# A change to a kernel

A Trainium2 kernel in raw Bass for eight cores. Each change is traced through the code before it is run; then its result is given, and at the end why.

## The inputs

From the reference program:

~~~python
kernel_name = 'mk_seq_postln_d1_jaxref_1024_1b75bf'
~~~

The reference program's inputs, by name, type and shape, before any split over the cores:

~~~text
L0_attn_x: float32 [8, 2048, 1024]
L0_attn_wq_w: float32 [1024, 1024]
L0_attn_wq_b: float32 [1024]
L0_attn_wk_w: float32 [1024, 1024]
L0_attn_wk_b: float32 [1024]
L0_attn_wv_w: float32 [1024, 1024]
L0_attn_wv_b: float32 [1024]
L0_attn_wo_w: float32 [1024, 1024]
L0_attn_wo_b: float32 [1024]
L0_ffn_wqkv: float32 [2, 1024, 1536]
L0_ffn_q_scale: float32 [2, 64]
L0_ffn_k_scale: float32 [2, 64]
L0_ffn_wo: float32 [2, 512, 1024]
L0_ffn_ln_g: float32 [2, 1024]
L0_ffn_ln_b: float32 [2, 1024]
L0_ffn_w1: float32 [2, 1024, 5460]
L0_ffn_b1: float32 [2, 5460]
L0_ffn_w2: float32 [2, 2730, 1024]
L0_ffn_b2: float32 [2, 1024]
~~~

## The kernel

This version passes the check below. Parts that the changes do not touch are left out, as marked.

~~~python
import contextlib
import collections
import itertools
import numpy as np
import ml_dtypes
import concourse.bass as bass
import concourse.mybir as mybir
from concourse.bass_utils import run_bass_kernel_spmd
F32 = mybir.dt.float32
BF16 = mybir.dt.bfloat16
AF = mybir.ActivationFunctionType
ALU = mybir.AluOpType
AX = mybir.AxisListType
BF = ml_dtypes.bfloat16
D = 1024
T = 2048
NT = T // 128
NF = D // 128
NP = 8
HD = 64
GSCALE = HD ** -0.5
LP = 4
WIN = 512
NW = T // WIN
HID = 2730
HIDP = 2816
NHC = HIDP // 128
QK_SCALE = 8.0
GOFF = 60.0
LOFF = 36.0
MASKED = -30000.0
SHUF_SWAP = [i ^ 1 for i in range(32)]
def _pair_perm():
    pp = np.empty(HD, np.int64)
    pp[0::2] = np.arange(32)
    pp[1::2] = np.arange(32) + 32
    return pp
def host_constants():
# ... lines 39 to 48 left out
    c["g_cos"] = np.tile(cos64, (2, 1)).astype(np.float32)
    c["g_sin"] = np.tile(sin64, (2, 1)).astype(np.float32)
# ... lines 51 to 57 left out
    def inter(even, odd):
        out = np.empty((64, T))
        out[0::2] = even; out[1::2] = odd
        return np.tile(out, (2, 1)).astype(np.float32)
# ... lines 62 to 70 left out
    ones2 = np.zeros((128, 128), np.float32)
# ... lines 72 to 75 left out
def prep_weights(inp):
# ... lines 77 to 79 left out
    def rows(a, k):
        m = a.shape[1]
        return np.ascontiguousarray(a.reshape(k, 128, m).transpose(1, 0, 2).reshape(128, k * m))
    def spread(v):
        return np.ascontiguousarray(np.broadcast_to(np.asarray(v).reshape(1, -1), (128, np.asarray(v).size)))
    wq = np.asarray(inp["L0_attn_wq_w"])[:, gperm]
    wk = np.asarray(inp["L0_attn_wk_w"])[:, gperm]
    wv = np.asarray(inp["L0_attn_wv_w"])
# ... lines 88 to 98 left out
    for l in range(2):
# ... lines 100 to 103 left out
        qs = np.tile(np.asarray(inp["L0_ffn_q_scale"][l])[perm], 2)
        ks = np.tile(np.asarray(inp["L0_ffn_k_scale"][l])[perm], 2)
# ... lines 106 to 123 left out
    def __init__(self):
        self.tr = self.qk = self.nk = self.mlp = self.w2 = None
        self.av, self.segs, self.done, self.ex = [], [], [], []
MM = {"V": 8, "K": 8, "Q": 8, "s": 1, "W": 8, "X": 8, "v": 8, "k": 8, "q": 8, "o": 4, "h": 8, "Y": 8}
PAIR_JOBS = [("K", 0), ("K", 1), ("s", 4), ("K", 2), ("s", 5), ("K", 3), ("s", 6), ("Q", 0), ("s", 7), ("Q", 1), ("s", 0),
             ("Q", 2), ("s", 1), ("Q", 3), ("s", 2), ("s", 3)]
LAYER_TILES = [[(4, 0, 0, 512)], [(5, 128, 0, 384), (7, 384, 384, 128)], [(6, 256, 0, 256), (1, 0, 256, 256)],
               [(3, 0, 0, 512)], [(2, 0, 0, 384), (0, 0, 384, 128)]]
def layer_units(w):
    if w > 0:
        return LAYER_TILES
    return [LAYER_TILES[0], LAYER_TILES[1], LAYER_TILES[2][:1]]
class Plan:
    def __init__(self):
        self.steps, self.jobs, self.units, self.chunks = [], [], [], []
        self.queue, self.open, self.pend = [], None, []
        self.later = collections.defaultdict(list)
        self.ended, self.banks = {}, []
        self.wide, self.turn = False, 0
        self.norms = []
        self.lns = []
        self.load()
        self.attention()
        self.layer(0)
        self.layer(1)
        self.index = {j: g for g, j in enumerate(self.jobs)}
    def bank(self, job):
        if self.wide:
            self.turn = (self.turn + 1) % 4
            return 4 + self.turn
        return 13 - max(6, self.banks[-1]) if self.banks else 6
    def now(self):
        return len(self.steps)
    def push(self, kind, l, a, b, ready=0):
        self.queue.append((ready, (kind, l, a, b)))
        self.queue.sort(key=lambda j: "ho".find(j[1][0]) % 3)
    def step(self, mm=0, qk=None, tr=None, mlp=None, w2=None, nk=None):
        s = Step()
        now = self.now()
        s.tr, s.qk, s.mlp, s.w2, s.nk = tr, qk, mlp, w2, nk
        while mm > 0:
            if self.open is None:
                i = next((i for i, (ready, _) in enumerate(self.queue) if ready <= now), None)
                if i is None or (len(s.done) > 1 and not self.wide):
                    break
                job = self.queue.pop(i)[1]
                self.open = [len(self.jobs), 0, MM[job[0]]]
                self.jobs.append(job)
                self.banks.append(self.bank(job))
            g, m0, end = self.open
            m1 = end if self.jobs[g][0] == "h" else min(end, m0 + mm)
            s.segs.append((g, m0, m1))
            mm -= 2 if self.jobs[g][0] == "h" else m1 - m0
            if m1 == end:
                s.done.append(g)
                self.open = None
            else:
                self.open[1] = m1
        if qk is not None:
            self.pend.append(qk)
        first = qk is not None and self.pend and self.units[self.pend[0]][2] and self.units[self.pend[0]][0] > 0
        while len(self.pend) > (3 if first else 2) or (qk is None and nk is None and self.pend and not s.av):
            s.av.append(self.pend.pop(0))
            first = False
        s.ex = self.later.pop(now, [])
        if self.lns and self.lns[0][0] <= now:
            _, l, t = self.lns[0]
            if t < 2 or ("h", l, t - 2, 0) in self.ended:
                self.lns.pop(0)
                s.ex.append(("L2", l + 1, t))
                self.push("h", l, t, 0, now + (3 if t < 12 else 2))
        self.steps.append(s)
        for g in s.done:
            self.ended[self.jobs[g]] = now
            self.follow(self.jobs[g], now)
        for u in s.av:
            if self.units[u][-1]:
                self.closed(self.units[u][0], now)
        return s
    def mm_left(self):
        return sum(2 if j[0] == "h" else MM[j[0]] for _, j in self.queue) + (self.open[2] - self.open[1] if self.open else 0)
    def follow(self, job, now):
        kind, l, a, b = job
        if kind == "s" and b == 3:
            self.later[now + 1].append(("G1", 0, a))
            self.later[now + 3].append(("G2", 0, a))
        elif kind == "W" and b == 1:
            self.later[now + 1].append(("L1", 0, a))
            self.later[now + 3].append(("L2", 0, a))
            self.push("X", 0, a, 0, now + 6)
        elif kind == "o" and b == 1:
            self.later[now + (4 if a < 12 else 3)].append(("L1", l + 1, a))
            self.lns.append((now + (6 if a < 12 else 5), l, a))
        elif kind in "kq":
            self.later[now + 1].append(("SQ", l, job))
            if kind == "q":
                self.norms.append((now + 2, l, a, b))
    def closed(self, n, now):
        kind, l, a, b = self.chunks[n]
        if kind == "g" and a == NP - 1:
            for t in range(4 * b, 4 * b + 4):
                for h in range(2):
                    self.push("W", 0, t, h, now + (8 if b < 3 else 4))
        elif kind == "l" and b == LP - 1 and a < NW - 1:
            for i in range(4):
                for h in range(2):
                    self.push("o", l, 4 * a + i, h, now + 3 + 4 * i)
    def load(self):
        for i in range(NT + 1):
            if i < NT:
                self.step(tr=i)
            if i > 0:
                self.push("V", 0, i - 1, 0)
                if i % 4 == 0:
                    self.push("K", 0, 0, i // 4 - 1)
                    self.push("Q", 0, 0, i // 4 - 1)
                    if i > 4:
                        self.push("s", 0, 0, 4 + i // 4 - 2)
                        self.push("s", 0, 0, i // 4 - 2)
            while self.queue:
                self.step(8)
        for t in range(4):
            self.push("V", 0, t, 1)
            if t < 2:
                self.push("s", 0, 0, 7 - 4 * t)
        while self.queue:
            self.step(8)
    def attention(self):
        for p in range(NP):
            if p < 4:
                for t in range(4 * p + 4, min(4 * p + 8, NT)):
                    self.push("V", 0, t, 1)
            if p < NP - 1:
                for kind, c in PAIR_JOBS:
                    self.push(kind, 0, p + 1, c)
            total = self.mm_left()
            given = 0
            for j in range(4):
                n = len(self.chunks)
                self.chunks.append(("g", 0, p, j))
                for kt in range(NT):
                    u = len(self.units)
                    self.units.append((n, kt, kt == 0, kt == NT - 1))
                    s = 16 * j + kt
                    if p < NP - 1:
                        want = min(total, -(-total * (s + 1) // 56))
                        self.step(want - given, qk=u)
                        given = want
                    else:
                        self.step(5, qk=u)
            assert p == NP - 1 or self.mm_left() == 0, (p, self.mm_left())
        while self.pend:
            self.step(8)
    def window_jobs(self, l, w):
        for c in range(LP):
            self.push("k", l, w, c)
            self.push("q", l, w, c)
            if c > 0 and c < 3:
                self.push("v", l, w, 2 * c - 2)
                self.push("v", l, w, 2 * c - 1)
    def norm(self, mm):
        if self.norms and self.norms[0][0] <= self.now():
            _, l, w, c = self.norms.pop(0)
            u = len(self.units)
            self.units.append((None, (l, w, c), False, False))
            self.later[self.now() + 1].append(("F", l, (w, c)))
            self.ended[("n", l, w, c)] = self.now()
            self.step(mm, nk=u)
    def layer(self, l):
        if l == 0:
            while any(j[0] == "W" for _, j in self.queue) or self.open:
                self.step(8)
        self.wide = True
        self.window_jobs(l, 0)
        for w in range(NW):
            if w + 1 < NW:
                self.window_jobs(l, w + 1)
            rest = LP * len(layer_units(w))
            for c in range(LP):
                n = len(self.chunks)
                self.chunks.append(("l", l, w, c))
                tiles = layer_units(w)
                for i in range(len(tiles)):
                    while not self.unit_ready(l, w, c):
                        if self.norms and self.norms[0][0] <= self.now():
                            self.norm(8)
                        else:
                            self.step(8)
                    self.wide = False
                    fill = max(4, -(-self.mm_left() // rest))
                    rest -= 1
                    self.norm(fill // 2)
                    u = len(self.units)
                    self.units.append((n, i, i == 0, i == len(tiles) - 1))
                    self.step(fill, qk=u)
        while self.queue or self.open or self.pend:
            self.step(8)
        for t in range(12, 16):
            for h in range(2):
                self.push("o", l, t, h)
        while self.queue or self.open:
            self.step(8)
        first = [(cc, b) for cc in range(3) for b in range(3)]
        for cc, b in first:
            self.step(mlp=(l, cc, b))
            if any(ready <= self.now() for ready, _ in self.queue):
                self.step(8)
        while self.later or self.lns or self.queue:
            self.step(8)
        rest = [(cc, 3) for cc in range(3)] + [(cc, b) for cc in range(3, NHC) for b in range(4)]
        for cc, b in rest:
            self.step(mlp=(l, cc, b))
        for t in range(NT):
            self.step(w2=(l, t))
            if l == 0 and t > 0:
                self.push("Y", l, t - 1, 0)
                self.step(8)
            if l == 1:
                self.later[self.now()].append(("L1", 3, t))
                self.later[self.now()].append(("L2", 3, t))
        if l == 0:
            self.push("Y", l, NT - 1, 0)
            self.step(8)
        while self.later:
            self.step()
    def unit_ready(self, l, w, c):
        need = ("n", l, w, c)
        if self.wide and self.open is not None or ("v", l, w, 3) not in self.ended:
            return False
        return need in self.ended and self.ended[need] + 2 < self.now()
class Sems:
    def __init__(self, nc, es):
        self.nc, self.es = nc, es
    def add(self, *names):
        for n in names:
            self.__setattr__(n, self.es.enter_context(self.nc.semaphore(n)))
# ... lines 360 to 362 left out
    def __init__(self):
        self.n = 0
    def up(self):
        self.n += 1
        return 1
def build_nc():
    nc = bass.Bass("TRN2", target_bir_lowering=False)
    X = nc.dram_tensor("x", [T, D], F32, kind="ExternalInput").ap()
    OUT = nc.dram_tensor("out", [T, D], F32, kind="ExternalOutput").ap()
    dins = {}
    def din(name, shape, dt=F32):
        dins[name] = nc.dram_tensor(name, list(shape), dt, kind="ExternalInput").ap()
# ... lines 375 to 387 left out
    spill_x2 = nc.dram_tensor("spill_x2", [T, D], F32, kind="Internal").ap()
    spill_x3 = nc.dram_tensor("spill_x3", [T, D], F32, kind="Internal").ap()
    spill_x1 = [nc.dram_tensor(f"spill_x1{l}", [T + 1, D], F32, kind="Internal").ap() for l in range(2)]
    plan = Plan()
    JOBS, INDEX, UNITS, CHUNKS, STEPS = plan.jobs, plan.index, plan.units, plan.chunks, plan.steps
    before, last, evicted, nv, ns = [], {}, [], 0, 0
    for g, job in enumerate(JOBS):
        before.append(last.get(plan.banks[g]))
        last[plan.banks[g]] = g
        if job[0] in "hY":
# ... lines 398 to 400 left out
            nv += 1
            evicted.append(("V", nv))
    lchunk = {c[1:]: n for n, c in enumerate(CHUNKS) if c[0] == "l"}
    NU = len(UNITS)
    units_of = [u for u, (n, i, f, z) in enumerate(UNITS) if f]
    sums_of = [u for u, (n, i, f, z) in enumerate(UNITS) if n is None]
    sum_unit = {UNITS[u][1]: u for u in sums_of}
    layer_u0 = [sum_unit[(l, 0, 0)] for l in range(2)]
    layer_u1 = [layer_u0[1], NU]
    valued = list(itertools.accumulate([0] + [int(n is not None) for n, i, f, z in UNITS]))
    wide_last = [[max(g for g, j in enumerate(JOBS) if j[1] == l and j[0] in "vkq" and plan.banks[g] == b)
                  for b in (4, 5)] for l in range(2)]
    mlp_order = [[st.mlp[1:] for st in STEPS if st.mlp is not None and st.mlp[0] == l] for l in range(2)]
    NM = len(mlp_order[0])
    def mlp_pair(i):
        if i < 9:
            return i % 3, i - 3 if i >= 3 else None
        p = (i - 9) % 4
        if i - 9 >= 4:
            return p, i - 4
        return p, 6 + p if p < 3 else None
# ... lines 422 to 424 left out
    with es:
        KB = 1024
        base = 3
        arena = es.enter_context(nc.sbuf_tensor("ARENA", [128, (207 - base) * KB // 4], F32)).ap()
        s = Sems(nc, es)
        m = Mem()
        def at(kb, elems, dt, p0=0, pn=128):
            size = 4 if dt == F32 else 2
            e0 = int((kb - base) * KB) // size
            return arena.bitcast(dt)[p0:p0 + pn, e0:e0 + elems]
        def small(name, cols, dt=F32):
            return es.enter_context(nc.sbuf_tensor(name, [128, cols], dt)).ap()
        ident = small("ident_s", 128, BF16)
        tri = small("tri_s", 512, BF16)
        ones2 = small("ones2_s", 128, BF16)
        bqk = small("bqk_s", 4 * NP)
# ... lines 441 to 453 left out
        PS = es.enter_context(nc.psum_tensor("PS", [128, 4096], F32)).ap()
        PSB = PS.bitcast(BF16)
        def bank(b, n=1):
            return PS[:, b * 512:(b + n) * 512]
        def bank16(b):
            return PSB[:, b * 1024:(b + 1) * 1024]
# ... lines 460 to 463 left out
        m.XIN = [at(83 + 4 * i, D, F32) for i in range(4)]
# ... lines 465 to 467 left out
        m.WV = [at(131 + 8 * i, NF * 512, BF16) for i in range(2)]
        m.WO = at(131, NF * D, BF16)
        m.COS, m.SIN = at(147, T, F32), at(155, T, F32)
        m.XR = [at(147 + 4 * i, D, F32) for i in range(4)]
        m.WQK = [at(163 + 4 * i, NF * 256, BF16) for i in range(2)]
        m.XB = [at(163 + 2 * i, D, BF16) for i in range(2)]
        m.BO = at(167, D, F32)
        m.TA = [at(171 + 4 * i, 512, F32) for i in range(2)]
        m.TB = [at(173 + 4 * i, 512, F32) for i in range(2)]
        m.SQ = [at(179 + i, 512, BF16) for i in range(2)]
        m.P = [at(181 + 2 * i, D, BF16) for i in range(3)]
        m.RAB = [at(187 + 4 * i, 1024, F32) for i in range(2)]
        m.RA = [at(187 + 4 * i, 512, F32) for i in range(2)]
        m.RB = [at(189 + 4 * i, 512, F32) for i in range(2)]
        m.R = [at(195 + 2 * i, 512, F32) for i in range(2)]
        m.BV = at(199, D, F32)
        m.LQK = at(35, NF * D, BF16)
        m.LV = at(51, NF * 512, BF16)
        m.LO = at(59, 4 * D, BF16)
        m.LNT = at(67, D, F32)
        m.kT = [[at(71 + 4 * w + c, 512, BF16) for c in range(LP)] for w in range(3)]
        m.vT = [[at(83 + 6 * w, 4 * 768, BF16)[:, i * 768:(i + 1) * 768] for i in range(4)] for w in range(3)]
        m.vall = at(83, 48 * 192, BF16).rearrange("p (b c) -> p b c", c=192)
        m.oT = [[at(101 + 4 * w + c, 512, BF16) for c in range(LP)] for w in range(2)]
        m.TR = [at(k, 512, F32) for k in (109, 111, 113, 123)]
        m.qT = [[at(115 + 4 * w + c, 512, BF16) for c in range(LP)] for w in range(2)]
        m.LB = at(125, D, F32)
        m.TAB = [at(k, 4 * 512, F32) for k in (59, 131, 139, 131)]
# ... lines 496 to 517 left out
        D_x = [s.D_x0, s.D_x1, s.D_x2, s.D_x3]
# ... lines 519 to 529 left out
        def exps(u):
            kind, l, a, b = CHUNKS[UNITS[u][0]]
            if valued[u] % 4 < 3:
                return m.P[valued[u] % 4]
            return P4[2 if kind == "l" else int(a >= 4)]
        def job_done(e, *job):
            e.wait_ge(s.T_pj, INDEX[job] + 1)
        def job_evicted(e, g):
            eng, n = evicted[g]
            if eng == "V":
                e.wait_ge(s.V_pj, n)
            else:
                e.wait_ge(s.S_pj, n)
        rope = {j: r for r, j in enumerate(j for j in JOBS if j[0] in "KQ")}
        rope_job = {r: j for j, r in rope.items()}
        def rope_index(p, idx):
            return rope[("Q", 0, p, idx) if idx < 4 else ("K", 0, p, idx - 4)]
        def lrope(l, w, r):
            return 32 * l + 8 * w + r
        def tab_ready(e, l, w):
            e.wait_ge(D_tab[w], 16 * ((2 * l + 1 + (w == 3)) if w % 2 else l + 1))
        def sums_used(e, n):
            if n < 32:
                e.wait_ge(s.P_ot, n + 1)
            else:
                e.wait_ge(s.V_ot, n - 31)
        def ln_index(stage, t):
            return 16 * stage + t
        def after_w2(e, l):
            e.wait_ge(s.T_w2, 16 * (l + 1))
        def sync_program(e):
            for i in range(2):
                e.dma_start(out=m.XIN[i], in_=X[i * 128:(i + 1) * 128, :]).then_inc(D_x[i], 16)
            e.dma_start(out=ident, in_=dins["ident"]).then_inc(s.D_c, 16)
            e.dma_start(out=tri, in_=dins["tri"]).then_inc(s.D_c, 16)
            e.dma_start(out=ones2, in_=dins["ones2"]).then_inc(s.D_c, 16)
            e.dma_start(out=bqk, in_=dins["bqk"]).then_inc(s.D_c, 16)
            for i in range(2, 4):
                e.dma_start(out=m.XIN[i], in_=X[i * 128:(i + 1) * 128, :]).then_inc(D_x[i], 16)
            e.dma_start(out=m.BV, in_=dins["bv"]).then_inc(s.D_bv, 16)
            for l in range(2):
                e.dma_start(out=sc[l], in_=dins[f"l{l}_sc"]).then_inc(s.D_sc, 16)
                e.dma_start(out=m.SR[l], in_=dins[f"l{l}_sr"]).then_inc(s.D_sc, 16)
            e.dma_start(out=m.COS, in_=dins["g_cos"]).then_inc(s.D_cs, 16)
            e.dma_start(out=m.SIN, in_=dins["g_sin"]).then_inc(s.D_cs, 16)
            for i in range(4, NT):
                e.wait_ge(s.V_xc, i - 3)
                e.dma_start(out=m.XIN[i % 4], in_=X[i * 128:(i + 1) * 128, :]).then_inc(D_x[i % 4], 16)
            for l in range(2):
                e.dma_start(out=spill_x1[l][0:1, 512:1024], in_=dins["zrow"]).then_inc(s.D_z, 16)
            e.wait_ge(s.T_av, 384)
            e.dma_start(out=m.TAB[0], in_=dins["xpos"][0]).then_inc(s.D_tab0, 16)
            job_done(e, "Q", 0, NP - 1, 3)
            e.dma_start(out=m.BO, in_=dins["bo"]).then_inc(s.D_bo, 16)
            e.wait_ge(s.V_rb, 64)
            for t in range(4):
                e.dma_start(out=m.XR[t], in_=X[t * 128:(t + 1) * 128, :]).then_inc(D_xr[t], 16)
            for t in range(NT):
                e.wait_ge(s.V_ln, ln_index(0, t) + 1)
                e.dma_start(out=spill_x2[t * 128:(t + 1) * 128, :], in_=m.XR[t % 4]).then_inc(D_st[t % 4], 16)
                if t + 4 < NT:
                    e.wait_ge(s.P_xb, t + 1)
                    e.wait_ge(D_st[t % 4], 16 * (t // 4 + 1))
                    e.dma_start(out=m.XR[t % 4], in_=X[(t + 4) * 128:(t + 5) * 128, :]).then_inc(D_xr[t % 4], 16)
            for l in range(2):
                sync_layer(e, l)
            for i in range(4):
                e.wait_ge(D_st[i], 16 * 12)
            for i in range(3):
                e.wait_ge(D_ms[i], 16 * (12 if i == 0 else 10))
# ... lines 600 to 664 left out
        def gpsimd_program(e):
            own, sq, xr, xb = Count(), Count(), Count(), Count()
            e.dma_start(out=m.WV[0], in_=dins["wv"][0]).then_inc(s.D_wv0, 16)
            e.dma_start(out=m.WQK[0], in_=dins["wqk"][0]).then_inc(s.D_qk0, 16)
            e.memset(m.Vall[:, :, 64:128], 1.0).then_inc(s.P_one, 1)
            e.dma_start(out=m.WV[1], in_=dins["wv"][1]).then_inc(s.D_wv1, 16)
            e.dma_start(out=m.WQK[1], in_=dins["wqk"][1]).then_inc(s.D_qk1, 16)
            normed = {}
            added = {}
            mtile = [0, 0]
            w1_next = [4, 4]
            for now, st in enumerate(STEPS):
                if st.qk is not None:
                    n, i = UNITS[st.qk][:2]
                    kind, l, a, b = CHUNKS[n]
                    if kind == "g" and b == 0 and i == 3:
                        gpsimd_weights(e, a)
                    if kind == "g" and a == NP - 1 and b == 0 and i == 6:
                        for t in range(4):
                            e.wait_ge(s.D_bo, 16)
                            e.wait_ge(D_xr[t], 16)
                            e.tensor_tensor(m.XR[t], m.XR[t], m.BO, ALU.add).then_inc(s.P_xr, xr.up())
                    if kind == "l" and b == 0 and i == 0 and a < NW - 1:
                        gpsimd_fold(e, l, a + 1)
                for g in st.done:
                    kind, l, a, b = JOBS[g]
                    if kind in "KQ":
                        r = rope[JOBS[g]]
                        dst = (m.KT if kind == "K" else m.QT)[a % 2][:, b * 512:(b + 1) * 512]
                        e.wait_ge(s.V_ra, r + 1)
                        e.wait_ge(s.V_rb, r + 1)
                        e.tensor_tensor(dst, m.TA[r % 2], m.TB[r % 2], ALU.add).then_inc(s.P_kq, 1)
                        if r >= 2:
                            k0, _, p0, c0 = rope_job[r - 2]
                            job_done(e, "s", 0, p0, c0 + (4 if k0 == "K" else 0))
                        e.wait_ge(s.P_kq, r + 1)
                        e.tensor_tensor(m.SQ[r % 2], dst, dst, ALU.mult).then_inc(s.P_sq, sq.up())
                    elif kind in "kq":
                        r = lrope(l, a, 2 * b + (kind == "q"))
                        tab = m.TAB[a][:, (1536 if kind == "k" else 512):(2048 if kind == "k" else 1024)]
                        e.wait_ge(s.V_ta, r + 1)
                        job_evicted(e, g)
                        e.wait_ge(s.P_tab, 8 * l + 2 * (a + 1))
                        if r >= 4:
                            e.wait_ge(s.V_kq, r - 3)
                        e.tensor_tensor(m.TR[r % 4], m.TB[r % 2], tab, ALU.mult).then_inc(s.P_own, own.up())
                        e.wait_ge(s.P_own, own.n)
                        e.tensor_tensor(m.TR[r % 4], m.TA[r % 2], m.TR[r % 4], ALU.add).then_inc(s.P_ab, 1)
                        if r % 32 == 7:
                            e.wait_ge(s.P_ab, r + 1)
                            e.dma_start(out=m.LO, in_=dins[f"l{l}_wo"]).then_inc(s.D_lo, 16)
                    elif kind == "W" and b == 1 and a == 15:
                        gpsimd_layer(e, 0)
                    if kind == "q" and a == NW - 1 and b == LP - 1:
                        for cc in range(4):
                            e.wait_ge(s.T_pj, g + 1)
# ... lines 721 to 783 left out
        def gpsimd_weights(e, p):
            if p + 2 < NP:
                job_done(e, "Q", 0, p, 3)
                e.dma_start(out=m.WQK[p % 2], in_=dins["wqk"][p + 2]).then_inc(D_qk[p % 2], 16)
            if p == 3:
                job_done(e, "V", 0, 15, 1)
                e.dma_start(out=m.WO, in_=dins["wo"]).then_inc(s.D_wo, 16)
            if p == 4:
                e.wait_ge(s.T_av, 256)
                e.dma_start(out=m.LQK, in_=dins["l0_wqk"]).then_inc(s.D_lw, 16)
                e.dma_start(out=m.LV, in_=dins["l0_wv"]).then_inc(s.D_lw, 16)
        def gpsimd_layer(e, l):
            if l == 0:
                job_done(e, "W", 0, 15, 1)
            else:
                after_w2(e, 0)
            gpsimd_fold(e, l, 0)
            e.memset(m.vall[:, :, 64:128], 1.0).then_inc(s.P_lone, 1)
        def gpsimd_fold(e, l, w):
            e.wait_ge(s.D_sc, 64)
            tab_ready(e, l, w)
            for k in (3, 1):
                tab = m.TAB[w][:, k * 512:(k + 1) * 512]
                e.tensor_scalar(tab, tab, sc[l][:, k:k + 1], None, ALU.mult).then_inc(s.P_tab, 1)
        def tensor_program(e):
            mtile = [0, 0]
            e.wait_ge(s.D_c, 64)
            for st in STEPS:
                if st.tr is not None:
                    i = st.tr
                    e.wait_ge(s.V_xc, i + 1)
                    if i >= 2:
                        e.wait_ge(s.S_xt, i - 1)
                    for c in range(NF):
                        k = e.transpose(bank16(i % 2)[:, c * 128:(c + 1) * 128], m.XC[i % 3][:, c * 128:(c + 1) * 128], ident)
                    k.then_inc(s.T_tr, 1)
                if st.qk is not None:
                    tensor_scores(e, st.qk)
                if st.nk is not None:
                    tensor_sums(e, st.nk)
                for g, m0, m1 in st.segs:
                    tensor_job(e, g, m0, m1)
                for u in st.av:
                    tensor_values(e, u)
                if st.mlp is not None:
                    l, cc, b = st.mlp
                    i = mtile[l]
                    mtile[l] += 1
                    tensor_hidden(e, l, i, cc, b)
                if st.w2 is not None:
                    tensor_output(e, *st.w2)
        def tensor_scores(e, u):
            n, i, first, final = UNITS[u]
            kind, l, a, b = CHUNKS[n]
            S = bank(2 * (u % 2), 2)
# ... lines 839 to 864 left out
        def masked(w, i):
            if i == 0 or (i == 2 and w == 0):
                return [(0, 0, 128)]
            if i in (1, 2):
                return [(0, 0, 128), (384, 0 if i == 1 else 256, 128)]
            return [(384, 256, 128)] if i == 3 else [(256, 256, 256)]
        def tensor_sums(e, u):
            l, w, c = UNITS[u][1]
            S = bank(2 * (u % 2), 2)
            r = lrope(l, w, 2 * c)
            e.wait_ge(s.S_exp, u - 1)
            if u in layer_u0 and l == 1:
                e.wait_ge(s.V_w2, 16)
            e.wait_ge(s.S_sq, r + 2)
            e.matmul(S[:, 0:512], ones2, m.SQL[r % 4], start=True, stop=True)
            e.matmul(S[:, 512:1024], ones2, m.SQL[r % 4 + 1], start=True, stop=True).then_inc(s.T_qk, 1)
        def tensor_values(e, u):
            n, i, first, final = UNITS[u]
            kind, l, a, b = CHUNKS[n]
            P = exps(u)
# ... lines 885 to 889 left out
            if kind == "g":
# ... lines 891 to 895 left out
                for h in range(2):
                    k = e.matmul(bank(4 + h), m.V[a][i][:, 64 * h:64 * h + 128], P[:, h * 512:(h + 1) * 512],
                                 start=first, stop=final)
                k.then_inc(s.T_av, 1)
            else:
                if first and b == 0:
                    job_evicted(e, INDEX[("v", l, a, 3)])
                    e.wait_ge(s.P_lone, l + 1)
                e.wait_ge(s.S_exp, u + 1)
                tiles = layer_units(a)[i]
                for j, (kt, q0, col, width) in enumerate(tiles):
# ... lines 907 to 912 left out
        def tensor_job(e, g, m0, m1):
# ... lines 914 to 930 left out
                                 start=c == 0, stop=c == 7)
            elif kind in "KQ":
                if m0 == 0:
                    e.wait_ge(s.S_xt, 4 * b + 4)
                    e.wait_ge(D_qk[a % 2], 16 * (a // 2 + 1))
                col = 128 if kind == "K" else 0
                for c in range(m0, m1):
                    k = e.matmul(out, m.WQK[a % 2][:, c * 256 + col:c * 256 + col + 128], m.XW[b][:, c, :],
                                 start=c == 0, stop=c == 7)
            elif kind == "s":
                r = rope_index(a, b)
                e.wait_ge(s.P_sq, r + 1)
                k = e.matmul(out, ones2, m.SQ[r % 2], start=True, stop=True)
            elif kind == "W":
                if m0 == 0:
                    e.wait_ge(s.P_ot, 28 + a // 4 + 1)
                    e.wait_ge(s.D_wo, 16)
                for c in range(m0, m1):
                    k = e.matmul(out, m.OT[c][:, a * 128:(a + 1) * 128], m.WO[:, c * D + b * 512:c * D + (b + 1) * 512],
# ... lines 950 to 1022 left out
        def vector_program(e):
# ... lines 1024 to 1027 left out
            e.memset(tiny, 1e-30).then_inc(s.V_cst, 1)
            e.memset(eps, 1e-5).then_inc(s.V_cst, 1)
            for now, st in enumerate(STEPS):
                if st.tr is not None:
                    i = st.tr
                    e.wait_ge(D_x[i % 4], 16 * (i // 4 + 1))
                    if i >= 3:
                        e.wait_ge(s.T_tr, i - 2)
                    e.tensor_copy(m.XC[i % 3], m.XIN[i % 4]).then_inc(s.V_xc, 1)
                for n in outs.pop(now, []):
                    kind, l, a, b = CHUNKS[n]
# ... lines 1039 to 1118 left out
        def vector_layer(e, l):
            if l == 0:
                job_done(e, "Q", 0, NP - 1, 3)
            else:
                e.wait_ge(s.T_g, NM)
            e.memset(m.XW[0][:, 4:8, 0:1], 0.0).then_inc(s.V_x0, 1)
        def vector_bound(e, l, own):
            e.wait_ge(s.D_sc, 64)
            for k in range(2):
                e.reduce_max(lm[:, k:k + 1], m.SR[l][:, 64 * k:64 * k + 64], axis=AX.X,
                             apply_absolute_value=True).then_inc(s.V_own, own.up())
            e.wait_ge(s.V_own, own.n)
            e.tensor_tensor(lbias[l], lm[:, 0:1], lm[:, 1:2], ALU.mult).then_inc(s.V_own, own.up())
            e.wait_ge(s.V_own, own.n)
            e.tensor_scalar(lbias[l], lbias[l], -1.02 * QK_SCALE, LOFF, ALU.mult, ALU.add).then_inc(s.V_lb, 1)
        def vector_mean(e, stage, t, own):
            k = ln_index(stage, t)
            st = stats[t % 4]
            if stage in (1, 2):
                e.wait_ge(D_sh[t % 4], 16 * (4 * (stage - 1) + t // 4 + 1))
                e.bn_stats(st[:, 6:12], m.XR[t % 4][:, 512:1024]).then_inc(s.V_own, own.up())
            e.wait_ge(s.V_own, own.n)
            if k >= 4:
                e.wait_ge(s.V_ln, k - 3)
            e.bn_aggr(mv[t % 4], st).then_inc(s.V_mv, 1)
# ... lines 1144 to 1235 left out
        def vector_final(e, l, w, c):
            e.wait_ge(s.S_ri, sums_of.index(sum_unit[(l, w, c)]) + 1)
            for i, dst in enumerate((m.kT[w % 3][c], m.qT[w % 2][c])):
                r = lrope(l, w, 2 * c + i)
                e.wait_ge(s.P_ab, r + 1)
                e.scalar_tensor_tensor(dst, m.RI[:, 512 * i:512 * i + 512], 1e12, m.TR[r % 4], ALU.min, ALU.mult).then_inc(s.V_kq, 1)
        def scalar_program(e):
# ... lines 1243 to 1247 left out
            for st in STEPS:
# ... lines 1249 to 1281 left out
                if st.nk is not None:
                    u = st.nk
                    l, w, c = UNITS[u][1]
                    r = lrope(l, w, 2 * c)
                    e.wait_ge(s.V_kq, r)
                    if l == 1 and r == 32:
                        job_done(e, "Y", 0, NT - 1, 0)
                    e.wait_ge(s.T_qk, u + 1)
                    e.activation(m.RI, bank(2 * (u % 2), 2), AF.Ln, bias=tiny).then_inc(s.S_exp, 1)
                    e.wait_ge(s.S_exp, u + 1)
                    e.activation(m.RI, m.RI, AF.Exp, scale=-0.5).then_inc(s.S_ri, 1)
# ... lines 1293 to 1386 left out
~~~

## The check

Each version is built for the chip and then run in the instruction-level simulator with its race detector on. The run must end, and the outputs must be finite and agree with the reference within bounds. A version can fail by a data race, a semaphore race, a deadlock, NaN or inf, wrong values, a read of memory that it has not written, or a refusal by the build. The simulator fills memory that was never written with NaN and refuses most reads of bytes that still belong to an earlier tile.

## Change 1, to the kernel above

~~~diff
--- before.py
+++ after.py
@@ -125,8 +125,8 @@
         self.tr = self.qk = self.nk = self.mlp = self.w2 = None
         self.av, self.segs, self.done, self.ex = [], [], [], []
 MM = {"V": 8, "K": 8, "Q": 8, "s": 1, "W": 8, "X": 8, "v": 8, "k": 8, "q": 8, "o": 4, "h": 8, "Y": 8}
-PAIR_JOBS = [("K", 0), ("K", 1), ("s", 4), ("K", 2), ("s", 5), ("K", 3), ("s", 6), ("Q", 0), ("s", 7), ("Q", 1), ("s", 0),
-             ("Q", 2), ("s", 1), ("Q", 3), ("s", 2), ("s", 3)]
+PAIR_JOBS = [("K", 0), ("K", 1), ("K", 2), ("s", 4), ("K", 3), ("s", 5), ("Q", 0), ("s", 6), ("Q", 1), ("s", 7),
+             ("Q", 2), ("s", 0), ("Q", 3), ("s", 1), ("s", 2), ("s", 3)]
 LAYER_TILES = [[(4, 0, 0, 512)], [(5, 128, 0, 384), (7, 384, 384, 128)], [(6, 256, 0, 256), (1, 0, 256, 256)],
                [(3, 0, 0, 512)], [(2, 0, 0, 384), (0, 0, 384, 128)]]
 def layer_units(w):
@@ -139,7 +139,9 @@
         self.queue, self.open, self.pend = [], None, []
         self.later = collections.defaultdict(list)
         self.ended, self.banks = {}, []
+        self.left = {}
         self.wide, self.turn = False, 0
+        self.begin = []
         self.norms = []
         self.lns = []
         self.load()
@@ -166,14 +168,17 @@
                 i = next((i for i, (ready, _) in enumerate(self.queue) if ready <= now), None)
                 if i is None or (len(s.done) > 1 and not self.wide):
                     break
-                job = self.queue.pop(i)[1]
+                job = self.queue[i][1]
+                if job[0] in "KQsV" and qk is not None and self.left.get(self.bank(job), -2) + 1 > now:
+                    break
+                self.queue.pop(i)
                 self.open = [len(self.jobs), 0, MM[job[0]]]
                 self.jobs.append(job)
                 self.banks.append(self.bank(job))
             g, m0, end = self.open
-            m1 = end if self.jobs[g][0] == "h" else min(end, m0 + mm)
+            m1 = end if self.jobs[g][0] in "hX" else min(end, m0 + mm)
             s.segs.append((g, m0, m1))
-            mm -= 2 if self.jobs[g][0] == "h" else m1 - m0
+            mm -= 2 if self.jobs[g][0] in "hX" else m1 - m0
             if m1 == end:
                 s.done.append(g)
                 self.open = None
@@ -195,13 +200,14 @@
         self.steps.append(s)
         for g in s.done:
             self.ended[self.jobs[g]] = now
+            self.left[self.banks[g]] = now + (2 if self.jobs[g][0] in "KQ" else 1)
             self.follow(self.jobs[g], now)
         for u in s.av:
             if self.units[u][-1]:
                 self.closed(self.units[u][0], now)
         return s
     def mm_left(self):
-        return sum(2 if j[0] == "h" else MM[j[0]] for _, j in self.queue) + (self.open[2] - self.open[1] if self.open else 0)
+        return sum(2 if j[0] in "hX" else MM[j[0]] for _, j in self.queue) + (self.open[2] - self.open[1] if self.open else 0)
     def follow(self, job, now):
         kind, l, a, b = job
         if kind == "s" and b == 3:
@@ -249,31 +255,38 @@
         while self.queue:
             self.step(8)
     def attention(self):
-        for p in range(NP):
+        for p in range(NP - 2):
             if p < 4:
                 for t in range(4 * p + 4, min(4 * p + 8, NT)):
                     self.push("V", 0, t, 1)
-            if p < NP - 1:
-                for kind, c in PAIR_JOBS:
-                    self.push(kind, 0, p + 1, c)
-            total = self.mm_left()
-            given = 0
-            for j in range(4):
+            for kind, c in PAIR_JOBS:
+                self.push(kind, 0, p + 1, c)
+            self.pairs([(p, j) for j in range(4)], 54, 3)
+        for kind, c in PAIR_JOBS:
+            self.push(kind, 0, NP - 1, c)
+        self.pairs([(6, 0), (6, 1)], 25, 4)
+        for p, j in ((7, 0), (7, 1), (6, 2), (7, 2), (6, 3), (7, 3)):
+            n = len(self.chunks)
+            self.chunks.append(("g", 0, p, j))
+            for kt in range(NT):
+                u = len(self.units)
+                self.units.append((n, kt, kt == 0, kt == NT - 1))
+                self.step(3, qk=u)
+        while self.pend:
+            self.step(8)
+    def pairs(self, chunks, steps, most):
+        total = self.mm_left()
+        given = 0
+        for s, ((p, j), kt) in enumerate(itertools.product(chunks, range(NT))):
+            if kt == 0:
                 n = len(self.chunks)
                 self.chunks.append(("g", 0, p, j))
-                for kt in range(NT):
-                    u = len(self.units)
-                    self.units.append((n, kt, kt == 0, kt == NT - 1))
-                    s = 16 * j + kt
-                    if p < NP - 1:
-                        want = min(total, -(-total * (s + 1) // 56))
-                        self.step(want - given, qk=u)
-                        given = want
-                    else:
-                        self.step(5, qk=u)
-            assert p == NP - 1 or self.mm_left() == 0, (p, self.mm_left())
-        while self.pend:
-            self.step(8)
+            u = len(self.units)
+            self.units.append((n, kt, kt == 0, kt == NT - 1))
+            want = min(total, -(-total * (s + 1) // steps))
+            self.step(min(most, want - given), qk=u)
+            given = total - self.mm_left()
+        assert self.mm_left() == 0, (chunks, self.mm_left())
     def window_jobs(self, l, w):
         for c in range(LP):
             self.push("k", l, w, c)
@@ -290,9 +303,7 @@
             self.ended[("n", l, w, c)] = self.now()
             self.step(mm, nk=u)
     def layer(self, l):
-        if l == 0:
-            while any(j[0] == "W" for _, j in self.queue) or self.open:
-                self.step(8)
+        self.begin.append(self.now())
         self.wide = True
         self.window_jobs(l, 0)
         for w in range(NW):
@@ -401,6 +412,7 @@
             nv += 1
             evicted.append(("V", nv))
     lchunk = {c[1:]: n for n, c in enumerate(CHUNKS) if c[0] == "l"}
+    gchunk = {c[2:]: n for n, c in enumerate(CHUNKS) if c[0] == "g"}
     NU = len(UNITS)
     units_of = [u for u, (n, i, f, z) in enumerate(UNITS) if f]
     sums_of = [u for u, (n, i, f, z) in enumerate(UNITS) if n is None]
@@ -408,7 +420,7 @@
     layer_u0 = [sum_unit[(l, 0, 0)] for l in range(2)]
     layer_u1 = [layer_u0[1], NU]
     valued = list(itertools.accumulate([0] + [int(n is not None) for n, i, f, z in UNITS]))
-    wide_last = [[max(g for g, j in enumerate(JOBS) if j[1] == l and j[0] in "vkq" and plan.banks[g] == b)
+    wide_last = [[max(g for g, j in enumerate(JOBS) if j[1] == l and j[0] in "vkqWX" and plan.banks[g] == b)
                   for b in (4, 5)] for l in range(2)]
     mlp_order = [[st.mlp[1:] for st in STEPS if st.mlp is not None and st.mlp[0] == l] for l in range(2)]
     NM = len(mlp_order[0])
@@ -474,7 +486,7 @@
         m.BO = at(167, D, F32)
         m.TA = [at(171 + 4 * i, 512, F32) for i in range(2)]
         m.TB = [at(173 + 4 * i, 512, F32) for i in range(2)]
-        m.SQ = [at(179 + i, 512, BF16) for i in range(2)]
+        m.SQ = [at(k, 512, BF16) for k in (179, 180, 205, 206)]
         m.P = [at(181 + 2 * i, D, BF16) for i in range(3)]
         m.RAB = [at(187 + 4 * i, 1024, F32) for i in range(2)]
         m.RA = [at(187 + 4 * i, 512, F32) for i in range(2)]
@@ -486,10 +498,9 @@
         m.LO = at(59, 4 * D, BF16)
         m.LNT = at(67, D, F32)
         m.kT = [[at(71 + 4 * w + c, 512, BF16) for c in range(LP)] for w in range(3)]
-        m.vT = [[at(83 + 6 * w, 4 * 768, BF16)[:, i * 768:(i + 1) * 768] for i in range(4)] for w in range(3)]
-        m.vall = at(83, 48 * 192, BF16).rearrange("p (b c) -> p b c", c=192)
-        m.oT = [[at(101 + 4 * w + c, 512, BF16) for c in range(LP)] for w in range(2)]
-        m.TR = [at(k, 512, F32) for k in (109, 111, 113, 123)]
+        m.vT = [[at(k, 768, BF16) for k in w] for w in ((83, 84.5, 87, 88.5), (91, 92.5, 95, 96.5), (99, 100.5, 109, 113))]
+        m.oT = [[at(k, 512, BF16) for k in w] for w in ((86, 90, 94, 98), (102, 105, 106, 203))]
+        m.TR = [at(k, 512, F32) for k in (103, 107, 111, 123)]
         m.qT = [[at(115 + 4 * w + c, 512, BF16) for c in range(LP)] for w in range(2)]
         m.LB = at(125, D, F32)
         m.TAB = [at(k, 4 * 512, F32) for k in (59, 131, 139, 131)]
@@ -558,23 +569,24 @@
         def after_w2(e, l):
             e.wait_ge(s.T_w2, 16 * (l + 1))
         def sync_program(e):
+            e.dma_start(out=ident, in_=dins["ident"]).then_inc(s.D_id, 16)
             for i in range(2):
                 e.dma_start(out=m.XIN[i], in_=X[i * 128:(i + 1) * 128, :]).then_inc(D_x[i], 16)
-            e.dma_start(out=ident, in_=dins["ident"]).then_inc(s.D_c, 16)
-            e.dma_start(out=tri, in_=dins["tri"]).then_inc(s.D_c, 16)
-            e.dma_start(out=ones2, in_=dins["ones2"]).then_inc(s.D_c, 16)
-            e.dma_start(out=bqk, in_=dins["bqk"]).then_inc(s.D_c, 16)
+            e.dma_start(out=m.BV, in_=dins["bv"]).then_inc(s.D_bv, 16)
             for i in range(2, 4):
                 e.dma_start(out=m.XIN[i], in_=X[i * 128:(i + 1) * 128, :]).then_inc(D_x[i], 16)
-            e.dma_start(out=m.BV, in_=dins["bv"]).then_inc(s.D_bv, 16)
+            for i in range(4, NT):
+                e.wait_ge(s.V_xc, i - 3)
+                e.dma_start(out=m.XIN[i % 4], in_=X[i * 128:(i + 1) * 128, :]).then_inc(D_x[i % 4], 16)
+                if i == 4:
+                    e.dma_start(out=ones2, in_=dins["ones2"]).then_inc(s.D_c, 16)
+                    e.dma_start(out=bqk, in_=dins["bqk"]).then_inc(s.D_c, 16)
+                    e.dma_start(out=tri, in_=dins["tri"]).then_inc(s.D_c, 16)
+                    e.dma_start(out=m.COS, in_=dins["g_cos"]).then_inc(s.D_cs, 16)
+                    e.dma_start(out=m.SIN, in_=dins["g_sin"]).then_inc(s.D_cs, 16)
             for l in range(2):
                 e.dma_start(out=sc[l], in_=dins[f"l{l}_sc"]).then_inc(s.D_sc, 16)
                 e.dma_start(out=m.SR[l], in_=dins[f"l{l}_sr"]).then_inc(s.D_sc, 16)
-            e.dma_start(out=m.COS, in_=dins["g_cos"]).then_inc(s.D_cs, 16)
-            e.dma_start(out=m.SIN, in_=dins["g_sin"]).then_inc(s.D_cs, 16)
-            for i in range(4, NT):
-                e.wait_ge(s.V_xc, i - 3)
-                e.dma_start(out=m.XIN[i % 4], in_=X[i * 128:(i + 1) * 128, :]).then_inc(D_x[i % 4], 16)
             for l in range(2):
                 e.dma_start(out=spill_x1[l][0:1, 512:1024], in_=dins["zrow"]).then_inc(s.D_z, 16)
             e.wait_ge(s.T_av, 384)
@@ -667,13 +679,20 @@
             e.dma_start(out=m.WV[0], in_=dins["wv"][0]).then_inc(s.D_wv0, 16)
             e.dma_start(out=m.WQK[0], in_=dins["wqk"][0]).then_inc(s.D_qk0, 16)
             e.memset(m.Vall[:, :, 64:128], 1.0).then_inc(s.P_one, 1)
-            e.dma_start(out=m.WV[1], in_=dins["wv"][1]).then_inc(s.D_wv1, 16)
-            e.dma_start(out=m.WQK[1], in_=dins["wqk"][1]).then_inc(s.D_qk1, 16)
             normed = {}
             added = {}
             mtile = [0, 0]
             w1_next = [4, 4]
             for now, st in enumerate(STEPS):
+                if now == plan.begin[0]:
+                    job_done(e, "W", 0, 11, 1)
+                    gpsimd_layer(e, 0)
+                if st.tr == 8:
+                    e.wait_ge(D_x[0], 48)
+                    e.dma_start(out=m.WV[1], in_=dins["wv"][1]).then_inc(s.D_wv1, 16)
+                if st.tr == 12:
+                    e.wait_ge(D_x[0], 64)
+                    e.dma_start(out=m.WQK[1], in_=dins["wqk"][1]).then_inc(s.D_qk1, 16)
                 if st.qk is not None:
                     n, i = UNITS[st.qk][:2]
                     kind, l, a, b = CHUNKS[n]
@@ -694,11 +713,11 @@
                         e.wait_ge(s.V_ra, r + 1)
                         e.wait_ge(s.V_rb, r + 1)
                         e.tensor_tensor(dst, m.TA[r % 2], m.TB[r % 2], ALU.add).then_inc(s.P_kq, 1)
-                        if r >= 2:
-                            k0, _, p0, c0 = rope_job[r - 2]
+                        if r >= 4:
+                            k0, _, p0, c0 = rope_job[r - 4]
                             job_done(e, "s", 0, p0, c0 + (4 if k0 == "K" else 0))
                         e.wait_ge(s.P_kq, r + 1)
-                        e.tensor_tensor(m.SQ[r % 2], dst, dst, ALU.mult).then_inc(s.P_sq, sq.up())
+                        e.tensor_tensor(m.SQ[r % 4], dst, dst, ALU.mult).then_inc(s.P_sq, sq.up())
                     elif kind in "kq":
                         r = lrope(l, a, 2 * b + (kind == "q"))
                         tab = m.TAB[a][:, (1536 if kind == "k" else 512):(2048 if kind == "k" else 1024)]
@@ -714,7 +733,9 @@
                             e.wait_ge(s.P_ab, r + 1)
                             e.dma_start(out=m.LO, in_=dins[f"l{l}_wo"]).then_inc(s.D_lo, 16)
                     elif kind == "W" and b == 1 and a == 15:
-                        gpsimd_layer(e, 0)
+                        job_done(e, "W", 0, 15, 1)
+                        for w in (1, 2):
+                            gpsimd_ones(e, w)
                     if kind == "q" and a == NW - 1 and b == LP - 1:
                         for cc in range(4):
                             e.wait_ge(s.T_pj, g + 1)
@@ -793,12 +814,14 @@
                 e.dma_start(out=m.LQK, in_=dins["l0_wqk"]).then_inc(s.D_lw, 16)
                 e.dma_start(out=m.LV, in_=dins["l0_wv"]).then_inc(s.D_lw, 16)
         def gpsimd_layer(e, l):
-            if l == 0:
-                job_done(e, "W", 0, 15, 1)
-            else:
+            if l == 1:
                 after_w2(e, 0)
             gpsimd_fold(e, l, 0)
-            e.memset(m.vall[:, :, 64:128], 1.0).then_inc(s.P_lone, 1)
+            for w in range(1 if l == 0 else 3):
+                gpsimd_ones(e, w)
+        def gpsimd_ones(e, w):
+            for i in range(4):
+                e.memset(m.vT[w][i].rearrange("p (q c) -> p q c", q=4)[:, :, 64:128], 1.0).then_inc(s.P_lone, 1)
         def gpsimd_fold(e, l, w):
             e.wait_ge(s.D_sc, 64)
             tab_ready(e, l, w)
@@ -807,7 +830,7 @@
                 e.tensor_scalar(tab, tab, sc[l][:, k:k + 1], None, ALU.mult).then_inc(s.P_tab, 1)
         def tensor_program(e):
             mtile = [0, 0]
-            e.wait_ge(s.D_c, 64)
+            e.wait_ge(s.D_id, 16)
             for st in STEPS:
                 if st.tr is not None:
                     i = st.tr
@@ -900,7 +923,7 @@
             else:
                 if first and b == 0:
                     job_evicted(e, INDEX[("v", l, a, 3)])
-                    e.wait_ge(s.P_lone, l + 1)
+                    e.wait_ge(s.P_lone, 12 * l + 4 * min(a + 1, 3))
                 e.wait_ge(s.S_exp, u + 1)
                 tiles = layer_units(a)[i]
                 for j, (kt, q0, col, width) in enumerate(tiles):
@@ -931,6 +954,8 @@
                                  start=c == 0, stop=c == 7)
             elif kind in "KQ":
                 if m0 == 0:
+                    if a == 0:
+                        e.wait_ge(s.D_c, 48)
                     e.wait_ge(s.S_xt, 4 * b + 4)
                     e.wait_ge(D_qk[a % 2], 16 * (a // 2 + 1))
                 col = 128 if kind == "K" else 0
@@ -940,10 +965,10 @@
             elif kind == "s":
                 r = rope_index(a, b)
                 e.wait_ge(s.P_sq, r + 1)
-                k = e.matmul(out, ones2, m.SQ[r % 2], start=True, stop=True)
+                k = e.matmul(out, ones2, m.SQ[r % 4], start=True, stop=True)
             elif kind == "W":
                 if m0 == 0:
-                    e.wait_ge(s.P_ot, 28 + a // 4 + 1)
+                    e.wait_ge(s.P_ot, gchunk[(NP - 1, a // 4)] + 1)
                     e.wait_ge(s.D_wo, 16)
                 for c in range(m0, m1):
                     k = e.matmul(out, m.OT[c][:, a * 128:(a + 1) * 128], m.WO[:, c * D + b * 512:c * D + (b + 1) * 512],
@@ -1028,8 +1053,7 @@
             e.memset(tiny, 1e-30).then_inc(s.V_cst, 1)
             e.memset(eps, 1e-5).then_inc(s.V_cst, 1)
             for now, st in enumerate(STEPS):
-                if st.tr is not None:
-                    i = st.tr
+                for i in ((0, 1, 2) if st.tr == 0 else () if st.tr is None or st.tr + 2 >= NT else (st.tr + 2,)):
                     e.wait_ge(D_x[i % 4], 16 * (i // 4 + 1))
                     if i >= 3:
                         e.wait_ge(s.T_tr, i - 2)
@@ -1284,7 +1308,9 @@
                     l, w, c = UNITS[u][1]
                     r = lrope(l, w, 2 * c)
                     e.wait_ge(s.V_kq, r)
-                    if l == 1 and r == 32:
+                    if r == 0:
+                        e.wait_ge(s.T_av, 512)
+                    if r == 32:
                         job_done(e, "Y", 0, NT - 1, 0)
                     e.wait_ge(s.T_qk, u + 1)
                     e.activation(m.RI, bank(2 * (u % 2), 2), AF.Ln, bias=tiny).then_inc(s.S_exp, 1)
~~~

### Trace

1. Hunks in order.
- `PAIR_JOBS`: the `s` jobs move later.
- `Plan`: `left` and `begin` are added; `step` gates K/Q/s/V by bank; an `X` job is issued whole at cost 2.
- `attention`/`pairs`: the last chunks become (6,0),(6,1),(7,0),(7,1),(6,2),(7,2),(6,3),(7,3).
- `layer`: the W drain is removed, so W/X may run in wide mode.
- `gchunk`; `wide_last` includes W and X.
- `m.SQ` gets four slots; `vT`, `oT` and `TR` move.
- `sync_program`: `D_id` is new, `D_c` totals 48, DMAs are reordered.
- gpsimd: `WV[1]`/`WQK[1]` loads are delayed; the layer start moves to `plan.begin[0]`; `gpsimd_ones` is new; `P_lone` counts 12 per layer.
- tensor: new waits on `D_id`, `D_c`, `gchunk`; the `s` matmul reads `SQ[r % 4]`.
- vector: `XC` copies run two tiles ahead.
- scalar: a wait on `T_av` 512.

2. Does the assertion `self.mm_left() == 0` hold in the tightest call, pairs([(6,0),(6,1)], 25, 4)? The total is 8·8+8 = 72 over 32 steps. K0 ends at step 2, K1 at 5, K2 at 7, s4 at 8. K3 shares K2's bank, where `left` = 9, so it starts at 10 and ends at 11. Then s5 at 12, Q0 14–15, s6 at 16, Q1 18–19, s7 at 20, Q2 22–23, s0 at 24, Q3 26–27, s1 at 28. s2 needs 29+1 <= now, so it runs at 30, and s3 in the other bank also at 30. The last step is 31, so the assertion holds with one step left. The other calls have at most 104 units over 64 steps at up to 3.

3. s3 of pair 7 ends at relative step 30, so `G1` falls at 31 and `G2` at 33, while the first scores of (7,0) are at 32. Could G2 wait behind work that needs it? Tensor at 33 needs only exponentials of older units for its score bank, and values issued there belong to the previous chunk. A G2 on vector can therefore be reached while scalar's exponential of the new unit waits. A scalar instruction queued at G2 would be another matter. The G1/G2 code is left out, so this remains a risk and not a finding.

4. SQ slots. For r >= 4 gpsimd waits for the `s` job of r-4. In pair order K0..K3,Q0..Q3, Q0 waits for s4, which precedes Q0 in `PAIR_JOBS`; Q1 waits for s5, ahead of Q0; Q3 waits for s7, ahead of Q2. K3 waits for the previous pair's Q3, whose s3 ended earlier. In the load phase r=4 (K2) waits for K0's s4, queued with tile group 8. Writer and reader both use r % 4, and `P_sq` r+1 orders the read. No cycle follows.

5. SQ bytes: `at(205,512,BF16)` and `at(206,...)` cover 205–207 KB. The arena is (207-3)·1024 bytes per partition with base 3, so the end is exactly 207 KB, in bounds. `BV` ends at 203 and `oT[1][3]` is 203–204. Other tenants are in left-out lines.

6. The moved layout: vT[0] is 83–86 and 87–90; vT[1] 91–94 and 95–98; vT[2] 99–102, 109–110.5, 113–114.5. oT is at 86, 90, 94, 98 and 102, 105, 106, 203, one KB each. TR is 103–105, 107–109, 111–113, 123–125; qT is 115–123. These sets are pairwise disjoint. The 0.5 KB offsets are element aligned.

7. Does the early layer start overwrite `OT`? Its address is left out, but each OT row holds 2048 bf16, 4 KB, with the last window in its fourth KB. The holes at 86, 90, 94, 98 fit eight rows from 83. On that layout vT[0] and TR[0..2] cover columns under 1536 only, and `job_done(e, "W", 0, 11, 1)` ends their reads. vT[2], which reaches into the fourth KB at 110 and 114, is set only after `job_done(e, "W", 0, 15, 1)`. This is consistent, though it is inferred.

8. Can gpsimd hang at `plan.begin[0]` waiting for W 11? (7,0) closes near relative step 18 and W starts near 26; three window groups take about 192 + 20 units, and 70 steps at 3 plus flush steps at 8 give about 226. W 11 thus ends about when the layer begins. Its predecessors' `XR` additions go by steps of earlier tiles; that code is left out, but tile 6 ends some twenty steps before tile 10 runs. No printed line closes a cycle.

9. W 12–15 sit in the queue ahead of window 0's jobs, because the flush closes (7,3) before `window_jobs(l, 0)`. They become ready four steps later, and `unit_ready` needs v 3 of window 0, which lies behind them. So W 15 ends before the first chunk, and before the fold of window 1 is reached. `wide_last` adds W and X for banks 4 and 5, which covers a last wide tenant of either kind.

10. `T_av` has 8·4·16 = 512 increments from the attention, so scalar's new wait can be met by the flush and orders `RI` after every values matmul of the attention. `kT` writes follow through `S_ri`. TR[3] at 123 is written after `V_ta`, which follows a k matmul; the Trainium skill's TensorE page says matmuls complete in program order, so older score reads are over.

11. `P_ot` for W now uses `gchunk[(7, a//4)]`: positions 26, 27, 29, 31, so the waits are 27, 28, 30, 32. These match the new chunk order. Thresholds 256 and 384 of `T_av` still mean pairs 0–3 and 0–5.

12. `P_lone`: layer 0 raises 4 and then 8; windows 0, 1, 2 wait for 4, 8, 12. Layer 1 raises 12 more and waits for 16, 20, 24. The memsets cover columns 64–127 of each 192, in tiles of 4·192 = 768 bf16.

13. Input side. At tr=0 vector copies tiles 0–2; at tr=j it copies j+2 into slot (j+2)%3 after `T_tr` j, which means transpose j-1 is done. At tr=13 it copies tile 15, the last. Tile 8's DMA waits for `V_xc` 5, reached at tr=2, so gpsimd's `D_x[0]` 48 is met; 64 needs tile 12 and `V_xc` 9, also early. Each `D_x` reload follows the copy of its slot, so increments do not mix.

14. `D_c` has three DMAs, 48 in total, awaited before the first K, and the full sum means all landed, as the Trainium skill's DMA page has it. `ident` has `D_id`. The `s.add` list is left out and the diff does not alter it, so whether `D_id` is declared there cannot be read. A left-out wait for `D_c` 64 would also hang; none is printed.

15. No printed line yields a race, a wrong count or an overlap. The riskiest new access is the early write of `vT[0]` and `TR` over finished attention data, closed by the wait for W 11. The remaining doubts are G2's late step and the undeclared-looking `D_id`. The forecast is a pass, with moderate confidence.

Verdict before the run: it passes the check (chance of passing: 64 in 100).

### Result

The version deadlocked.

~~~text
DeadlockException: Deadlock detected!
simulate(): machine quiescent with 5 timeline(s) still parked — deadlock:
  Core 0: PL waits for PE, PE waits for DVE, DVE waits for PL.
  Core 0: PL is stuck at I-1255 (EventSemaphore, just before kernel.py:765): T_pj (Sem151) is 177 and must be >= 178. PE I-6758 (Matmult, kernel.py:989) would add 1, but comes 9 instructions after I-6749, where PE is stuck; 238 more instructions would add to it.
  Core 0: PE is stuck at I-6749 (EventSemaphore, just before kernel.py:989): V_pj (Sem170) is 175 and must be >= 176. DVE I-17189 (TensorTensor, kernel.py:1232) would add 1, but comes 1 instruction after I-17188, where DVE is stuck; 192 more instructions would add to it.
  Core 0: DVE is stuck at I-17188 (EventSemaphore, just before kernel.py:1232): P_xr (Sem191) is 7 and must be >= 8. PL I-1258 (TensorTensor, kernel.py:770) would add 1, but comes 3 instructions after I-1255, where PL is stuck; 40 more instructions would add to it.
  Core 0: ACT is stuck at I-21209 (EventSemaphore, just before kernel.py:1293): T_qk (Sem152) is 485 and must be >= 486. PE I-6764 (Matmult, kernel.py:871) would add 1, but comes 15 instructions after I-6749, where PE is stuck; 202 more instructions would add to it.
  Core 0: SP is stuck at I-113 (EventSemaphore, just before kernel.py:605): P_xb (Sem192) is 3 and must be >= 4. PL I-1256 (TensorCopy, kernel.py:765) would add 1, but comes 1 instruction after I-1255, where PL is stuck; 12 more instructions would add to it.
~~~

## Trying a fix

PE waits for V_pj 176 before job 177, DVE for P_xr 8, PL for T_pj 178; ACT and SP only follow. The 160 jobs V, K, Q, s come first, then W of tiles 0-3 (160-167), X 0 (168), W of tiles 4-7 (169-176) and X 1 (177). So X 1 needs the bank of job 175, W(7,0), whose eviction needs XR of tile 7. PL adds that after copying tile 3 into XB, whose slot X 1 frees (likely, from left-out lines). The change's `self.step(3, qk=u)` slows W, so (7,1) closes and queues W 4-7 before X 1 is pushed. The sort in `push` keeps arrival order. X must go ahead of W once ready; the same order would put late X jobs behind W 12-15 and the window jobs. Mending the sort covers both and keeps the new pace.

~~~diff
--- before.py
+++ after.py
@@ -159,5 +159,5 @@
     def push(self, kind, l, a, b, ready=0):
         self.queue.append((ready, (kind, l, a, b)))
-        self.queue.sort(key=lambda j: "ho".find(j[1][0]) % 3)
+        self.queue.sort(key=lambda j: "hoX".find(j[1][0]) % 4)
     def step(self, mm=0, qk=None, tr=None, mlp=None, w2=None, nk=None):
         s = Step()
~~~

A ready X now precedes W and window jobs, and its six-step delay stays, so the XB copy is still planned first. X 1 comes long before W(7,0), which breaks the cycle; the tail with W 12-15 keeps the same spacing. No X is queued during `pairs`, so its assertion is untouched. The first fault may hide one in the early layer start or in wide banks 4 and 5, whose waits are left out. A pass is more likely than not. Chance of passing: 69 in 100.

The patched version deadlocked.

~~~text
DeadlockException: Deadlock detected!
simulate(): machine quiescent with 5 timeline(s) still parked — deadlock:
  Core 0: PL waits for an instruction of its own.
  Core 0: PL is stuck at I-1421 (EventSemaphore, just before kernel.py:729): P_tab (Sem193) is 2 and must be >= 4. PL I-1477 (TensorScalarPtr, kernel.py:830) would add 1, but comes 56 instructions after this wait, on the same engine; 13 more instructions would add to it.
  Core 0: ACT is stuck at I-21373 (EventSemaphore, just before kernel.py:1316): V_kq (Sem174) is 6 and must be >= 8. DVE I-17511 (TensorScalarPtr, kernel.py:1265) would add 1, but comes 6 instructions after I-17505, where DVE is stuck; 57 more instructions would add to it.
[cut]
~~~

### A second try, on top of the first

The first fault is gone; another, hidden behind it, now shows. PL waits for P_tab 4, so at a window 1 `k` or `q` job, while the fold raising it comes with window 0's first chunk unit. ACT's wait for V_kq 8 is the norm of window 1, also planned before that unit. DVE's line is cut. `unit_ready` refuses while `self.wide` and a job is open. An X counts 2, so `step(8)` does X and six of the next job's eight matmuls; each later step ends with a job open, v 3 included, and window 1 slips in. The change brought this: X cost 2 and no drain of W or of an open job before `wide`. One cure is for the wide loop to finish an open job in its next step, so that this step ends on a job boundary; dropping the test instead would leave banks 4 and 5 open.

~~~diff
--- before.py
+++ after.py
@@ -317,8 +317,9 @@
                 for i in range(len(tiles)):
                     while not self.unit_ready(l, w, c):
+                        mm = self.open[2] - self.open[1] if self.wide and self.open is not None else 8
                         if self.norms and self.norms[0][0] <= self.now():
-                            self.norm(8)
+                            self.norm(mm)
                         else:
-                            self.step(8)
+                            self.step(mm)
                     self.wide = False
                     fill = max(4, -(-self.mm_left() // rest))
~~~

An open job is now finished exactly, so the step that ends v 3 leaves none open and the first chunk unit, with its fold, comes before any window 1 job. Layer 1 has no X and keeps its schedule, and `unit_ready` keeps its guard. The few extra short steps leave less work within the delays counted in steps. A race in the early layer start, or a left-out wait for banks 4 and 5, may still appear, since the simulation has not gone beyond this point. Chance of passing: 62 in 100.

The patched version passed the check.

The runs confirm that the sort edit clears the first cycle and, with it in place, the second diff clears the second fault; no run tested the second diff alone, and the patched version was not run on a chip. "each later step ends with a job open" is too strong: every X shifts the boundary by two more. The patch cures both faults; it gives up full steps of 8 where a job was cut. The unguarded `self.later[now + 3]` for L2 still relies on spacing.

## Why change 1 failed

First fault: of the ready jobs of equal rank, the one pushed first leaves the queue first, and a job that frees a ring slot must be issued before the producer that needs it if behind that producer it would wait for the producer's bank. Take (7,0) as closing at step c. W 0–3 are ready at c+8 and (7,1) closes at c+16. At 5 units a step W 1 ended by c+14, so X 1 was queued first; at 3 it ends near c+18.

Second fault: `unit_ready` needs a step that ends with no job open. Before the change the drain loop closed the open job, and `m1 - m0` charged an X 8 units, so steps of 8 in wide mode ended on job boundaries. With the cost of 2 and no drain that is chance, and the sort edit moved late X jobs ahead of window 0's remaining jobs. No run shows whether the change would meet this fault without the sort edit.

The semaphore waits are the kernel's own, so a chip would hang too (not run).

The trace in hindsight. Step 8 went wrong. Its "W 11 thus ends about when the layer begins" did not hold in the run: it counted when W 11 ends without asking whether the order of the X jobs in the queue lets it be reached, and the run stopped before job 177. Its "No printed line closes a cycle" could not settle the matter, since the waits on `T_pj`, `V_pj` and `P_xr` that close it are in left-out lines. Step 1 noted X's new cost, but no step followed `self.push("X", 0, a, 0, now + 6)` through the sort key. The printed code showed the risk: four `m.XR` slots, sync's `e.wait_ge(s.P_xb, t + 1)` before each reload, and the rate cut to 3.

Step 9 cited `unit_ready` for v 3 only and passed over its test of `self.open`, though step 1 had noted the removed drain. The patched version adds that alignment back.

Step 15's forecast of a pass was false, since it left the X order out of its risks. Its doubts do not hold up as the failure: the build succeeded, so `D_id` is declared, and the first run reached job 177, past all 64 `s` jobs.

To carry over. When a change slows or reorders a first-in, first-out job plan, list the resulting job order and check that each consumer that frees a ring slot (here X, for `m.XB` and then `m.XR`) is issued before the producer that needs that slot. When it changes a job's cost, check also every test that relies on steps ending on job boundaries.
